# A change to a kernel

A Trainium2 kernel in raw Bass. Each change is traced through the code before it is run; then its result is given, and at the end why.

## The inputs

The reference program's inputs, by name, type and shape:

~~~text
x: float32 [8, 64, 256, 256]
L0_conv_weight_real: float32 [64, 64, 32, 32]
L0_conv_weight_imag: float32 [64, 64, 32, 32]
L1_conv_weight: float32 [64, 16, 3, 3]
L1_conv_bias: float32 [64]
L2_conv_kernel: float32 [7, 7]
L3_conv_w_in: float32 [384, 64]
L3_conv_w_dw: float32 [384, 1, 3, 3]
L3_conv_fft_filter: float32 [384, 1, 1, 8, 5]
L3_conv_w_out: float32 [64, 192]
~~~

## The kernel

This version passes the check below. Parts that the changes do not touch are left out, as marked.

~~~python
import numpy as np
import concourse.bass as bass
from concourse import mybir
from contextlib import ExitStack
FP32 = mybir.dt.float32
ALU = mybir.AluOpType
ACT = mybir.ActivationFunctionType
C, H, W = 64, 256, 256
P = 128
GROUPS = 32
MODES = 32
EPS = 1e-5
BANK = 512
CT = 8
# ... lines 15 to 23 left out
    def sbuf(self, name, shape):
        return self.stack.enter_context(self.nc.sbuf_tensor(f"{self.name}_{name}", shape, FP32))
    def psum(self, name, shape):
        return self.stack.enter_context(self.nc.psum_tensor(f"{self.name}_{name}", shape, FP32))
    def sem(self, name):
        return self.stack.enter_context(self.nc.semaphore(f"{self.name}_{name}"))
# ... lines 30 to 54 left out
        step = s.sem("step")
# ... lines 56 to 128 left out
def spectral_forward(nc, x, consts, moments, modes_in, B):
    K2 = 2 * MODES
    NX = 4
# ... lines 132 to 156 left out
            def load(b, t):
                for half in range(2):
                    src = x[b, t * CT:(t + 1) * CT, half * P:(half + 1) * P, :].rearrange("c h w -> h c w")
                    sp.dma_start(x_tile[t % NX][:, half, :, :], src).then_inc(x_loaded[t % NX], 16)
# ... lines 161 to 235 left out
def spectral_mix(nc, w_real, w_imag, stats_dram, modes_in, modes_out, B):
    MC = 4 * MODES
    NCH = MODES * MODES // MC
    MB = BANK // C
    NB = MC // MB
    with Stage(nc, "mix") as s:
        norm = s.sbuf("norm", [P, B, 2])
        scale = s.sbuf("scale", [P, 2, B])
# ... lines 244 to 250 left out
        step = s.sem("step")
# ... lines 252 to 348 left out
        y_stored = [s.sem(f"y_stored{i}") for i in range(4)]
# ... lines 350 to 362 left out
        def rows_of(t, b, i, dram):
            return dram[b * 2 + i, t * CT:(t + 1) * CT, :, :].rearrange("c (f h) w -> f h c w", f=2)
# ... lines 365 to 497 left out
DILATIONS = (1, 6, 12, 18)
GROUP = C // len(DILATIONS)
SLOTS = P // GROUP
RUN = SLOTS - 2
# ... lines 502 to 513 left out
    for i, (_, last) in enumerate(dilated_rows(d)):
        last = min(last, RUN)
# ... lines 516 to 527 left out
def dilated_conv(nc, x, y, taps_dram, bias_dram, stats_dram, slot_masks, moments, B):
    NG = len(DILATIONS)
    NX = 3
    PAIR = BANK // W
# ... lines 532 to 567 left out
    with Stage(nc, "dil") as s:
        raw = [s.sbuf(f"raw{i}", [P, LARGEST, W]) for i in range(NX)]
        normed = [s.sbuf(f"normed{i}", [P, LARGEST, W + 2 * MARGIN]) for i in range(NX)]
        taps = s.sbuf("taps", [P, NG, 3, P])
        bias = s.sbuf("bias", [P, NG])
# ... lines 573 to 577 left out
        ps = [s.psum(f"ps{i}", [P, PAIR, W]) for i in range(8)]
# ... lines 579 to 618 left out
            def load(b, c):
                for src, dst in transfers(x, b, c, loads):
                    sp.dma_start(dst, src).then_inc(loaded[c % NX], 16)
            def store(b, c):
                for dst, src in transfers(y, b, c, stores):
                    sp.dma_start(dst, src).then_inc(stored[c % NX], 16)
# ... lines 625 to 627 left out
            def image(b, first, last):
                for c in range(NC):
                    sp.wait_ge(out_ready, b * NC + c + 1)
                    store(b, c)
                    if c + AHEAD < NC or not last:
                        if c > 0:
                            sp.wait_ge(stored[(c - 1) % NX], finished(stores, b, c - 1))
                        elif not first:
                            sp.wait_ge(stored[NX - 1], finished(stores, b - 1, NC - 1))
                        if c + AHEAD < NC:
                            load(b, c + AHEAD)
                        else:
                            load(b + 1, c + AHEAD - NC)
# ... lines 641 to 653 left out
        def _(act):
            act.wait_ge(kinds_ready, 1)
            with act.Fori(0, B) as b:
                for c, (g, c0, c1) in enumerate(chunks):
# ... lines 658 to 662 left out
                    while j < c1:
# ... lines 664 to 667 left out
                        last = nc.scalar.activation(normed[i][:, j - c0:end - c0, MARGIN:MARGIN + W],
                                                    raw[i][:, j - c0:end - c0, :], ACT.Identity,
                                                    scale=scale[:, 0:1], bias=scale[:, 1:2])
# ... lines 671 to 694 left out
        def _(dve):
# ... lines 696 to 707 left out
            with dve.Fori(0, B) as b:
                m = 0
                for c, (g, c0, c1) in enumerate(chunks):
                    for _, j0, j1 in items[c]:
                        dve.wait_ge(item_done, b * NI + m + 1 + NI)
                        here = raw[c % NX][:, j0 - c0:j1 - c0, :]
# ... lines 714 to 731 left out
def dilated_constants():
    slot = np.arange(P) // GROUP
    pair = np.arange(P) % GROUP // 2
    first, last = np.meshgrid(np.arange(SLOTS), np.arange(SLOTS), indexing="ij")
# ... lines 736 to 738 left out
        for part, (j0, j1, last) in enumerate(dilated_parts(d)):
# ... lines 740 to 745 left out
def depthwise_mish(nc, x, y, consts, kernel_all, kernel_halo, stats_dram, moments, B):
    NS, NU = 4, 4
    UC = CT // 2
    HALO = (0, 32)
    with Stage(nc, "dw") as s:
# ... lines 751 to 753 left out
        edge = [s.sbuf(f"edge{i}", [P, CT, W]) for i in range(2)]
# ... lines 755 to 767 left out
        ps = [s.psum(f"ps{i}", [P, UC, W]) for i in range(NU)]
# ... lines 769 to 771 left out
        step = s.sem("step")
        x_loaded = [s.sem(f"x_loaded{i}") for i in range(NS)]
        y_stored = [s.sem(f"y_stored{i}") for i in range(NS)]
# ... lines 775 to 777 left out
        conv_done = s.sem("conv_done")
# ... lines 779 to 784 left out
        chain = s.sem("chain")
        unit_free = s.sem("unit_free")
        y_ready = s.sem("y_ready")
# ... lines 788 to 795 left out
        def rows_of(dram, b, t):
            return dram[b, t * CT:(t + 1) * CT, :, :].rearrange("c (f h) w -> f h c w", f=2)
# ... lines 798 to 805 left out
        def _(sp):
# ... lines 807 to 809 left out
            def load(b, t, first=False):
                n = t % NS
                if not first:
                    sp.wait_ge(y_stored[n], b * (32 * NT // NS) + 32 * (t // NS))
                for half in range(2):
                    sp.dma_start(x_tile[n][:, half, :, :], rows_of(x, b, t)[half]).then_inc(x_loaded[n], 16)
                sp.dma_start(norm[n][:, :, :], stats_dram[b, t * CT:(t + 1) * CT, :].partition_broadcast(P)
                             ).then_inc(x_loaded[n], 16)
# ... lines 818 to 820 left out
            def image(b, first, last):
                for t in range(NT):
                    sp.wait_ge(y_ready, b * NT + t + 1)
                    for half in range(2):
                        sp.dma_start(rows_of(y, b, t)[half], x_tile[t % NS][:, half, :, :]
                                     ).then_inc(y_stored[t % NS], 16)
                    nt = t + AHEAD
                    if nt < NT:
                        load(b, nt, first and nt < NS)
                    elif not last:
                        load(b + 1, nt - NT)
# ... lines 832 to 853 left out
        def _(act):
# ... lines 855 to 867 left out
            def image(b, first, last):
                for t in range(NT):
                    for u in range(NU):
                        at = b * (NT * NU) + t * NU + u
                        i = u % 2
                        act.wait_ge(cap_ready, at + 1)
                        nc.scalar.activation(power[i][:, :, :], capped[i][:, :, :], ACT.Exp).then_inc(exp_ready, 1)
                        act.wait_ge(denom_ready, at + 1)
                        nc.scalar.activation(recip[i][:, :, :], denom[i][:, :, :], ACT.Ln).then_inc(log_ready, 1)
                        act.wait_ge(log_ready, at + 1)
                        nc.scalar.activation(recip[i][:, :, :], recip[i][:, :, :], ACT.Exp, scale=-1.0
                                             ).then_inc(recip_ready, 1)
                        if u == 0 and t < NT - 1:
                            normalise(b, t + 1)
                        elif u == 0 and not last:
                            normalise(b + 1, 0)
# ... lines 884 to 908 left out
        def _(dve):
            done = [0]
            def chained(instruction):
                done[0] += 1
                instruction.then_inc(step, 1)
                dve.wait_ge(step, done[0])
# ... lines 915 to 934 left out
            nc.vector.sem_inc(unit_free, NU)
            mo = moments[:, :, :].rearrange("p (b g) k -> p b g k", b=B)
            with dve.Fori(0, B) as b:
                for t in range(NT):
# ... lines 939 to 942 left out
                    def cap(u):
                        at, _, _, i = place_of(u)
                        dve.wait_ge(conv_done, at + 1)
                        nc.vector.tensor_scalar(capped[i][:, :, :], ps[u][:, :, :], 20.0, None, ALU.min
                                                ).then_inc(cap_ready, 1)
                    def fraction(u):
# ... lines 949 to 951 left out
                        nc.vector.scalar_tensor_tensor(top, e, 2.0, e, ALU.add, ALU.mult).then_inc(numer_ready, 1)
                        dve.wait_ge(numer_ready, at + 1)
                        nc.vector.tensor_scalar(denom[i][:, :, :], top, 2.0, None, ALU.add).then_inc(denom_ready, 1)
                        nc.vector.tensor_tensor(top, ps[u][:, :, :], top, ALU.mult).then_inc(unit_free, 1)
                    def finish(u):
                        at, part, half, i = place_of(u)
                        c0 = part * UC
                        here = x_tile[n][:, half, c0:c0 + UC, :]
                        down, top, r = denom[i][:, :, :], numer[i][:, :, :], recip[i][:, :, :]
                        dve.wait_ge(recip_ready, at + 1)
                        nc.vector.tensor_tensor(down, down, r, ALU.mult).then_inc(chain, 1)
                        dve.wait_ge(chain, at * CH + 1)
                        nc.vector.scalar_tensor_tensor(down, down, 2.0, r, ALU.subtract, ALU.mult).then_inc(chain, 1)
                        dve.wait_ge(chain, at * CH + 2)
                        dve.wait_ge(unit_free, at + 1 + NU)
                        nc.vector.tensor_tensor(top, top, down, ALU.mult).then_inc(chain, 1)
                        dve.wait_ge(chain, at * CH + 3)
                        nc.vector.tensor_tensor(here, here, top, ALU.subtract).then_inc(summed, 1)
# ... lines 970 to 980 left out
                    last.then_inc(y_ready, 1)
                    dve.wait_ge(y_ready, b * NT + t + 1)
                    nc.vector.sem_inc(may_aggregate, 1)
# ... lines 984 to 992 left out
    for kw in range(KS):
# ... lines 994 to 998 left out
def mish_kernels(kernel):
    turned = kernel[::-1, ::-1]
    k_all = np.broadcast_to(turned.reshape(1, KS * KS), (P, KS * KS))
    k_halo = np.zeros((P, KS), kernel.dtype)
    for first in (0, 32):
        k_halo[first:first + KR * KS] = np.repeat(turned.T, KR, axis=0)
    return np.ascontiguousarray(k_all), k_halo
PATCH = 8
CIN = 384
def patch_filter_block(nc, x, y, consts, w_in, w_dw, filt, w_out, stats_dram, B):
    S = H // PATCH
    NB = 4
    HW_ = W // 2
# ... lines 1012 to 1028 stand in the diff
        ident32 = s.sbuf("ident32", [P, 32])
        to_freq = s.sbuf("to_freq", [P, PX])
        to_pixel = s.sbuf("to_pixel", [P, PX])
# ... lines 1032 to 1039 stand in the diff
        ps_y = s.psum("ps_y", [P, 2, BANK])
        ps_conv = s.psum("ps_conv", [P, 4, 2, W])
        consts_loaded = s.sem("consts_loaded")
# ... lines 1043 to 1097 stand in the diff
            v = dram[b].rearrange("c (q r) (k f w) -> q f c r k w", r=PATCH, k=2, f=2)
            return v[q, f]
        def rows_of(dram, b, q, parity):
            v = dram[b].rearrange("c (q r e) w -> q e c r w", e=2, r=PATCH // 2)
            return v[q, parity]
        def patches(i, k, ct, p):
            half = grid[i][:, ct, 1:PATCH + 1, 1 + k * HW_:1 + (k + 1) * HW_]
            return half.rearrange("p r (j a c) -> p a j r c", a=2, c=PATCH)[:, p]
        @block.sync
        def _(sp):
# ... lines 1108 to 1111 left out
            for f in range(2):
                hp = slice(f * C, (f + 1) * C)
                small += [(norm[hp, :, :], stats_dram.rearrange("b c k -> c b k")), (w_in_s[hp, :], w_in)]
            for dst, src in small:
                sp.dma_start(dst, src).then_inc(consts_loaded, 16)
            assert len(small) == NCONSTS
            sp.wait_ge(setup_ready, SETUPS)
            def load_in(b, q, i):
                v = x_in[i % NX]
# ... lines 1121 to 1138 stand in the diff
            def step(b, q, i, last):
# ... lines 1140 to 1158 stand in the diff
                    for i in range(NB):
                        step(b, j * NB + i, i, last)
                for q in range(S - tail, S):
                    step(b, q, q % NB, last)
            if B > 1:
# ... lines 1164 to 1171 stand in the diff
                nc.gpsimd.memset(grid[i][:, :, :, 0:1], 0.0)
                nc.gpsimd.memset(grid[i][:, :, :, W + 1:W + 2], 0.0)
            nc.gpsimd.memset(zero[:, :, :], 0.0).then_inc(setup_ready, 1)
        @block.tensor
        def _(pe):
# ... lines 1177 to 1180 left out
            def go():
                nc.tensor.sem_inc(may_start, 1)
            def turn():
# ... lines 1184 to 1189 left out
                last.then_inc(turned_done, 1)
            def transform():
                for k in range(2):
                    for j in range(NJ):
                        at = (k * NJ + j) * PX
                        for p in range(2):
                            for f in range(2):
# ... lines 1197 to 1199 left out
                                if k == 1 and j == NJ - 1:
                                    last.then_inc(spectrum_done, 1)
            def project(ps, k, j):
                for f in range(2):
                    nc.tensor.matmul(ps[:, f, 0:CIN],
                                     spectrum[f * C:(f + 1) * C, k, j, :, :].rearrange("p a b -> p (a b)"),
                                     w_in_s[f * C:(f + 1) * C, :], start=True, stop=True).then_inc(wide_done, 1)
            def invert(ps, k, ct):
                for f in range(2):
                    for j in range(NJ):
                        at = (f * NJ + j) * PX
                        for p in range(2):
                            for h in range(2):
# ... lines 1213 to 1216 left out
                                if f == 1 and j == NJ - 1:
                                    last.then_inc(grid_done, 1)
            def taps(i, ct):
                for t in range(TAPS):
                    kh, kw = divmod(t, 3)
                    for j in range(4):
                        for g in range(4):
                            gp, jp = slice(32 * g, 32 * g + 32), slice(32 * j, 32 * j + 32)
                            last = nc.tensor.matmul(ps_conv[jp, g, :, :], diag[gp, ct, t, :],
                                                    grid[i][gp, ct, 2 * j + kh:2 * j + kh + 2, kw:kw + W],
# ... lines 1227 to 1243 stand in the diff
                    n = number(made)
# ... lines 1245 to 1251 stand in the diff
                if made:
                    pe.wait_ge(wide_scaled, n * 2 + 1)
# ... lines 1254 to 1327 stand in the diff
        @block.scalar
        def _(act):
            act.wait_ge(consts_loaded, 16 * NCONSTS)
            act.wait_ge(setup_ready, SETUPS)
            def normalise(strip):
                b, q, i = strip
                m = number(strip)
                act.wait_ge(in_loaded[i % NX], 16 * S * b + q // NX * 32 + 32)
                if not (isinstance(m, int) and m == 0):
                    act.wait_ge(turned_done, m)
                nc.scalar.sem_inc(may_start, 1)
# ... lines 1339 to 1341 left out
                                     ).then_inc(normed_ready, 1)
            def turn_copy(strip):
                m = number(strip)
                act.wait_ge(turned_done, m + 1)
# ... lines 1346 to 1380 stand in the diff
                none = zero[:, :, :].broadcast_to([P, CTS, W])
                if edge(strip, 0):
                    last = nc.scalar.activation(rows(i, 0), none, ACT.Copy)
                else:
                    nc.scalar.activation(rows(i, 0), rows(before, PATCH), ACT.Copy)
                    last = nc.scalar.activation(rows(before, PATCH + 1), rows(i, 1), ACT.Copy)
                if edge(strip, S - 1):
# ... lines 1388 to 1403 stand in the diff
                    grid_copy(made, ps_x, 0, 0)
                    grid_copy(made, ps_y, 0, 1)
# ... lines 1406 to 1418 stand in the diff
                    grid_copy(made, ps_y, 1, 0)
                    grid_copy(made, ps_x, 1, 1)
                    grid_copy(made, ps_y, 1, 2)
                    halo_copies(made)
                if begun:
                    for j in range(NJ):
                        wide_copy(begun, ps_y if j % 2 else ps_x, 0, j)
            steps(act, step)
# ... lines 1427 to 1433 stand in the diff
            last.then_inc(setup_ready, 1)
# ... lines 1435 to 1529 stand in the diff
    r, c = np.meshgrid(np.arange(n), np.arange(n), indexing="ij")
    basis, spread = [], []
    for kx, ky in [(kx, ky) for ky in range(n // 2 + 1) for kx in range(n)]:
        own = ky in (0, n // 2)
# ... lines 1534 to 1537 left out
        gain = np.zeros((n, n // 2 + 1))
# ... lines 1539 to 1548 left out
def channel_order():
    h = CIN // 2
    return np.concatenate([np.r_[C * t:C * (t + 1), h + C * t:h + C * (t + 1)] for t in range(CIN // P)])
def projection_layouts(w_in, w_dw, filt, w_out):
    order = channel_order()
# ... lines 1554 to 1560 stand in the diff
        return nc.dram_tensor(name, shape, FP32, kind="Internal").ap()
    shape = [B, C, H, W]
    x1, x2, x3 = (scratch(f"x{i}", shape) for i in (1, 2, 3))
    stats = [scratch(f"norm{i}", [B, C, 2]) for i in range(4)]
# ... lines 1565 to 1585 left out
def kernel(x, L0_conv_weight_real, L0_conv_weight_imag, L1_conv_weight, L1_conv_bias, L2_conv_kernel,
# ... lines 1587 to 1589 left out
    B = x.shape[0]
    consts = {**constants(), **dilated_constants(), **mish_constants(), **patch_constants()}
    kernel_all, kernel_halo = mish_kernels(np.asarray(L2_conv_kernel))
    w_in, w_dw, filt, w_out = projection_layouts(*map(np.asarray, (L3_conv_w_in, L3_conv_w_dw, L3_conv_fft_filter,
# ... lines 1594 to 1609 left out
    build(nc, B, consts=const_aps, y=y, **ins)
    r = run_bass_kernel_spmd(nc, [{**arrays, **tables}], core_ids=[0])
    return r.results[0]["out_y"]
~~~

## The check

Each version is built for the chip and then run in the instruction-level simulator with its race detector on. The run must end, and the outputs must be finite and agree with the reference within bounds. A version can fail by a data race, a semaphore race, a deadlock, NaN or inf, wrong values, a read of memory that it has not written, or a refusal by the build. The simulator fills memory that was never written with NaN and refuses most reads of bytes that still belong to an earlier tile.

## Change 1, to the kernel above

~~~diff
--- before.py
+++ after.py
@@ -1012,17 +1012,22 @@
     PX = PATCH * PATCH
     NJ = 4
     CTS = CIN // P
+    PTS = CTS - 1
     TAPS = 9
+    CHAIN = TAPS - 1
+    HR = PATCH // 2
     NX = 2
     with Stage(nc, "l3") as s:
         x_in = [s.sbuf(f"x_in{i}", [P, PATCH, HW_]) for i in range(NX)]
-        x_res = [s.sbuf(f"x_res{i}", [P, PATCH // 2, W]) for i in range(NX)]
+        x_res = s.sbuf("x_res", [P, PATCH // 2, W])
         normed = s.sbuf("normed", [P, 2 * NJ * 2, PATCH, PATCH])
         grid = [s.sbuf(f"grid{i}", [P, CTS, PATCH + 2, W + 2]) for i in range(NB)]
         turned = s.sbuf("turned", [P, 2, NJ, P])
         spectrum = s.sbuf("spectrum", [P, 2, NJ, 2, PX])
         wide = [s.sbuf(f"wide{k}", [P, 2, NJ, CIN]) for k in range(2)]
-        gated = [s.sbuf(f"gated{t}", [P, 2, 2, W]) for t in range(CTS)]
+        gated = [[s.sbuf(f"gated{i}{t}", [P, 2, 2, W]) for t in range(PTS)] for i in range(2)]
+        acc = [s.sbuf(f"acc{h}", [P, HR, W]) for h in range(2)]
+        product = s.sbuf("product", [P, HR, W])
         norm = s.sbuf("norm", [P, B, 2])
         zero = s.sbuf("zero", [P, 1, 1])
         ident = s.sbuf("ident", [P, P])
@@ -1032,8 +1037,8 @@
         gain = s.sbuf("gain", [P, CIN])
         w_in_s = s.sbuf("w_in", [P, CIN])
         w_dw_s = s.sbuf("w_dw", [P, CTS, TAPS])
-        diag = s.sbuf("diag", [P, CTS, TAPS, 32])
-        w_out_s = s.sbuf("w_out", [P, 2 * CTS, C])
+        diag = s.sbuf("diag", [P, PTS, TAPS, 32])
+        w_out_s = s.sbuf("w_out", [P, 2 * PTS + 1, C])
         spread = x_in[0][0:40, 0, 0:P]
         filt_s = x_in[1][0:40, 0:3, :]
         ps_x = s.psum("ps_x", [P, 2, BANK])
@@ -1043,55 +1048,63 @@
         gain_done = s.sem("gain_done")
         setup_ready = s.sem("setup_ready")
         in_loaded = [s.sem(f"in_loaded{i}") for i in range(NX)]
-        res_loaded = [s.sem(f"res_loaded{i}") for i in range(NX)]
-        y_stored = [s.sem(f"y_stored{i}") for i in range(NX)]
+        res_loaded = s.sem("res_loaded")
+        y_stored = s.sem("y_stored")
         normed_ready = s.sem("normed_ready")
         may_start = s.sem("may_start")
         turned_done = s.sem("turned_done")
-        turned_act = s.sem("turned_act")
-        turned_dve = s.sem("turned_dve")
+        turned_ready = s.sem("turned_ready")
         spectrum_done = s.sem("spectrum_done")
-        spectrum_act = s.sem("spectrum_act")
-        spectrum_dve = s.sem("spectrum_dve")
+        spectrum_ready = s.sem("spectrum_ready")
         wide_done = s.sem("wide_done")
-        wide_act = s.sem("wide_act")
-        wide_dve = s.sem("wide_dve")
+        wide_ready = s.sem("wide_ready")
         wide_scaled = s.sem("wide_scaled")
         grid_done = s.sem("grid_done")
-        grid_act = s.sem("grid_act")
-        grid_dve = s.sem("grid_dve")
+        grid_ready = s.sem("grid_ready")
         halo_ready = s.sem("halo_ready")
         conv_done = s.sem("conv_done")
         gelu_ready = s.sem("gelu_ready")
         gate_ready = s.sem("gate_ready")
+        base_ready = s.sem("base_ready")
+        chain = s.sem("chain")
+        side_ready = s.sem("side_ready")
+        product_ready = s.sem("product_ready")
         out_done = s.sem("out_done")
         y_ready = s.sem("y_ready")
         block = s.block()
         WIDES, WIDE_TILES, GRIDS, GRID_TILES, SPECTRUM_TILES = 2 * NJ, 2, 2 * CTS, 4, 4
-        CONV_TILES, OUT_TILES, GELUS = 16, 8, 2 * CTS
+        CONV_TILES, OUT_TILES, GELUS = 16, 4, 2 * PTS
         NCONSTS, SETUPS = 12, 3
         def number(strip):
             return strip[0] * S + strip[1]
         def steps(eng, step):
-            step(None, None, (0, 0, 0))
-            step(None, (0, 0, 0), (0, 1, 1))
-            step(None, (0, 1, 1), (0, 2, 2))
-            def image(b, last):
+            step(None, None, None, (0, 0, 0))
+            step(None, None, (0, 0, 0), (0, 1, 1))
+            step(None, None, (0, 1, 1), (0, 2, 2))
+            def image(b, first, last):
                 def ahead(q, i, lead):
                     if isinstance(q, int) and q + lead >= S:
                         return None if last else (b + 1, q + lead - S, (i + lead) % NB)
                     return b, q + lead, (i + lead) % NB
-                with eng.Fori(0, S // NB - 1) as j:
+                def strip(q, i):
+                    before = None if first and isinstance(q, int) and q == 0 else (b, q - 1, (i - 1) % NB)
+                    step(before, (b, q, i), ahead(q, i, 2), ahead(q, i, 3))
+                if first:
                     for i in range(NB):
-                        q = j * NB + i
-                        step((b, q, i), ahead(q, i, 2), ahead(q, i, 3))
+                        strip(i, i)
+                with eng.Fori(1 if first else 0, S // NB - 1) as j:
+                    for i in range(NB):
+                        strip(j * NB + i, i)
                 for i in range(NB):
-                    q = S - NB + i
-                    step((b, q, i), ahead(q, i, 2), ahead(q, i, 3))
+                    strip(S - NB + i, i)
+                if last:
+                    step((b, S - 1, NB - 1), None, None, None)
+            image(0, True, B == 1)
+            if B > 2:
+                with eng.Fori(1, B - 1) as b:
+                    image(b, False, False)
             if B > 1:
-                with eng.Fori(0, B - 1) as b:
-                    image(b, False)
-            image(B - 1, True)
+                image(B - 1, False, True)
         def edge(strip, value):
             return isinstance(strip[1], int) and strip[1] == value
         def half_of(dram, b, q, f):
@@ -1121,18 +1134,15 @@
                 for f in range(2):
                     sp.dma_start(v[f * C:(f + 1) * C, :, :].rearrange("p r (k w) -> p r k w", k=2),
                                  half_of(x, b, q, f)).then_inc(in_loaded[i % NX], 16)
-            def load_res(b, q, i):
+            def load_res(b, q):
                 for e in range(2):
-                    sp.dma_start(x_res[i % NX][e * C:(e + 1) * C, :, :], rows_of(x, b, q, e)
-                                 ).then_inc(res_loaded[i % NX], 16)
-            def store(b, q, i):
+                    sp.dma_start(x_res[e * C:(e + 1) * C, :, :], rows_of(x, b, q, e)).then_inc(res_loaded, 16)
+            def store(b, q):
                 for e in range(2):
-                    sp.dma_start(rows_of(y, b, q, e), x_res[i % NX][e * C:(e + 1) * C, :, :]
-                                 ).then_inc(y_stored[i % NX], 16)
+                    sp.dma_start(rows_of(y, b, q, e), x_res[e * C:(e + 1) * C, :, :]).then_inc(y_stored, 16)
             for q in range(NX):
                 load_in(0, q, q)
-            for q in range(NX):
-                load_res(0, q, q)
+            load_res(0, 0)
             for q in range(NX, 5):
                 sp.wait_ge(normed_ready, q - NX + 1)
                 load_in(0, q, q)
@@ -1140,19 +1150,19 @@
                 n = b * S + q
                 def ahead(lead, load):
                     if not isinstance(q, int) or q + lead < S:
-                        load(b, q + lead, i + lead)
+                        load(b, q + lead)
                     elif not last:
-                        load(b + 1, q + lead - S, i + lead)
-                def next_in(*strip):
+                        load(b + 1, q + lead - S)
+                def next_in(b, q):
                     sp.wait_ge(normed_ready, n + 4)
-                    load_in(*strip)
-                def next_res(*strip):
-                    sp.wait_ge(y_stored[i % NX], 16 * b * S + q // NX * 32 + 32)
-                    load_res(*strip)
+                    load_in(b, q, i + 5)
+                def next_res(b, q):
+                    sp.wait_ge(y_stored, 32 * n + 32)
+                    load_res(b, q)
                 ahead(5, next_in)
                 sp.wait_ge(y_ready, n + 1)
-                store(b, q, i)
-                ahead(NX, next_res)
+                store(b, q)
+                ahead(1, next_res)
             def image(b, last):
                 tail = 2 * NB
                 with sp.Fori(0, (S - tail) // NB) as j:
@@ -1164,8 +1174,7 @@
                 with sp.Fori(0, B - 1) as b:
                     image(b, False)
             image(B - 1, True)
-            for i in range(NX):
-                sp.wait_ge(y_stored[i], 32 * (B * S // NX))
+            sp.wait_ge(y_stored, 32 * B * S)
         @block.gpsimd
         def _(pool):
             for i in range(NB):
@@ -1227,17 +1236,22 @@
                                                     start=(t == 0), stop=(t == TAPS - 1))
                             if t == TAPS - 1:
                                 last.then_inc(conv_done, 1)
-            def output():
-                for a in range(2 * CTS):
+            def output(i):
+                for a in range(2 * PTS):
                     for e in range(2):
                         for j in range(4):
                             jp = slice(32 * j, 32 * j + 32)
-                            last = nc.tensor.matmul(ps_conv[e * C:(e + 1) * C, j, 0, :], w_out_s[jp, a, :],
-                                                    gated[a // 2][jp, a % 2, e, :],
-                                                    start=(a == 0), stop=(a == 2 * CTS - 1))
-                            if a == 2 * CTS - 1:
+                            nc.tensor.matmul(ps_conv[e * C:(e + 1) * C, j, 0, :], w_out_s[jp, a, :],
+                                             gated[i % 2][a // 2][jp, a % 2, e, :], start=(a == 0), stop=False)
+                for r in range(2):
+                    for h in range(2):
+                        for e in range(2):
+                            hp = slice(h * C, (h + 1) * C)
+                            last = nc.tensor.matmul(ps_conv[e * C:(e + 1) * C, 2 * h + r, 0, :], w_out_s[hp, 2 * PTS, :],
+                                                    product[hp, 2 * r + e, :], start=False, stop=True)
+                            if r == 1:
                                 last.then_inc(out_done, 1)
-            def step(conv, made, begun):
+            def step(ended, conv, made, begun):
                 if conv:
                     q, ci = number(conv), conv[2]
                 if made:
@@ -1245,7 +1259,10 @@
                 if begun:
                     m = number(begun)
                 if conv:
-                    pe.wait_ge(y_ready, q)
+                    if not (isinstance(q, int) and q < 2):
+                        pe.wait_ge(y_ready, q - 1)
+                    elif q == 1:
+                        pe.wait_ge(gate_ready, PTS)
                     pe.wait_ge(halo_ready, q + (1 if edge(conv, S - 1) else 2))
                     go()
                     taps(ci, 0)
@@ -1254,74 +1271,62 @@
                     go()
                     invert(ps_x, 0, 0)
                     invert(ps_y, 0, 1)
-                    pe.wait_ge(grid_act, n * GRIDS + 1)
-                    pe.wait_ge(grid_dve, n * GRIDS + 1)
+                    pe.wait_ge(grid_ready, n * GRIDS + 1)
                     go()
                     invert(ps_x, 0, 2)
                 if begun:
                     pe.wait_ge(normed_ready, m + 1)
                     if made:
-                        pe.wait_ge(grid_act, n * GRIDS + 2)
-                        pe.wait_ge(grid_dve, n * GRIDS + 2)
+                        pe.wait_ge(grid_ready, n * GRIDS + 2)
                     go()
                     turn()
+                if made:
+                    pe.wait_ge(grid_ready, n * GRIDS + 3)
+                    go()
+                    project(ps_x, 1, 0)
+                    if begun:
+                        pe.wait_ge(turned_ready, m + 1)
+                        go()
+                    project(ps_y, 1, 1)
+                    for j in range(2, NJ):
+                        pe.wait_ge(wide_ready, n * WIDES + NJ + j - 1)
+                        go()
+                        project(ps_y if j % 2 else ps_x, 1, j)
                 if conv:
-                    pe.wait_ge(gate_ready, q * CTS + 1)
+                    pe.wait_ge(gate_ready, q * PTS + 1)
                     go()
                     taps(ci, 1)
                 if made:
-                    pe.wait_ge(grid_act, n * GRIDS + 3)
-                    pe.wait_ge(grid_dve, n * GRIDS + 3)
-                    go()
-                    project(ps_x, 1, 0)
-                    if begun:
-                        pe.wait_ge(turned_act, m + 1)
-                        pe.wait_ge(turned_dve, m + 1)
-                        go()
-                    project(ps_y, 1, 1)
-                    for j in range(2, NJ):
-                        pe.wait_ge(wide_act, n * WIDES + NJ + j - 1)
-                        pe.wait_ge(wide_dve, n * WIDES + NJ + j - 1)
-                        go()
-                        project(ps_y if j % 2 else ps_x, 1, j)
-                if conv:
-                    pe.wait_ge(gate_ready, q * CTS + 2)
-                    go()
-                    taps(ci, 2)
-                if made:
                     pe.wait_ge(wide_scaled, n * 2 + 2)
                 if begun:
-                    pe.wait_ge(turned_act, m + 1)
-                    pe.wait_ge(turned_dve, m + 1)
+                    pe.wait_ge(turned_ready, m + 1)
                     go()
                     transform()
                 if made:
                     go()
                     invert(ps_y, 1, 0)
                     if begun:
-                        pe.wait_ge(spectrum_act, m + 1)
-                        pe.wait_ge(spectrum_dve, m + 1)
+                        pe.wait_ge(spectrum_ready, m + 1)
                         go()
                     invert(ps_x, 1, 1)
-                    pe.wait_ge(grid_act, n * GRIDS + 4)
-                    pe.wait_ge(grid_dve, n * GRIDS + 4)
+                    pe.wait_ge(grid_ready, n * GRIDS + 4)
                     go()
                     invert(ps_y, 1, 2)
-                if conv:
-                    pe.wait_ge(gate_ready, q * CTS + 3)
+                if ended:
+                    a = number(ended)
+                    if conv:
+                        pe.wait_ge(gate_ready, q * PTS + 2)
+                    pe.wait_ge(product_ready, 2 * a + 2)
                     go()
-                    output()
+                    output(ended[2])
                 if begun:
                     for j in range(NJ):
                         if j >= 2:
-                            pe.wait_ge(wide_act, m * WIDES + j - 1)
-                            pe.wait_ge(wide_dve, m * WIDES + j - 1)
+                            pe.wait_ge(wide_ready, m * WIDES + j - 1)
                         elif made:
-                            pe.wait_ge(grid_act, n * GRIDS + 5 + j)
-                            pe.wait_ge(grid_dve, n * GRIDS + 5 + j)
+                            pe.wait_ge(grid_ready, n * GRIDS + 5 + j)
                         else:
-                            pe.wait_ge(spectrum_act, m + 1)
-                            pe.wait_ge(spectrum_dve, m + 1)
+                            pe.wait_ge(spectrum_ready, m + 1)
                         go()
                         project(ps_y if j % 2 else ps_x, 0, j)
             steps(pe, step)
@@ -1346,35 +1351,38 @@
                 if not (isinstance(m, int) and m == 0):
                     act.wait_ge(spectrum_done, m * SPECTRUM_TILES)
                 nc.scalar.sem_inc(may_start, 1)
-                nc.scalar.activation(turned[:, 0, :, :], ps_y[:, 0, :].rearrange("p (j c) -> p j c", j=NJ), ACT.Copy
-                                     ).then_inc(turned_act, 1)
+                nc.scalar.activation(turned[:, :, :, :], ps_y[:, :, :].rearrange("p k (j c) -> p k j c", j=NJ), ACT.Copy
+                                     ).then_inc(turned_ready, 1)
             def spectrum_copy(strip):
                 m = number(strip)
                 act.wait_ge(spectrum_done, (m + 1) * SPECTRUM_TILES)
                 if not (isinstance(m, int) and m == 0):
                     act.wait_ge(wide_done, m * (WIDES * WIDE_TILES))
                 nc.scalar.sem_inc(may_start, 1)
-                nc.scalar.activation(spectrum[:, :, :, 0, :],
-                                     ps_x[:, 0, :].rearrange("p (k j b) -> p k j b", k=2, j=NJ), ACT.Copy
-                                     ).then_inc(spectrum_act, 1)
+                nc.scalar.activation(spectrum[:, :, :, :, :].rearrange("p k j a b -> p a (k j) b"),
+                                     ps_x[:, :, :].rearrange("p a (j b) -> p a j b", b=PX), ACT.Copy
+                                     ).then_inc(spectrum_ready, 1)
             def wide_copy(strip, ps, k, j):
                 n = number(strip)
                 act.wait_ge(wide_done, (n * WIDES + k * NJ + j + 1) * WIDE_TILES)
                 if j == 0 and not (isinstance(n, int) and n == 0):
                     act.wait_ge(grid_done, ((n - 1) * GRIDS + (k + 1) * CTS) * GRID_TILES)
                 nc.scalar.sem_inc(may_start, 1)
-                nc.scalar.activation(wide[k][:, 0, j, :], ps[:, 0, 0:CIN], ACT.Copy).then_inc(wide_act, 1)
+                nc.scalar.activation(wide[k][:, :, j, :], ps[:, :, 0:CIN], ACT.Copy).then_inc(wide_ready, 1)
             def grid_copy(strip, ps, k, ct):
                 n, i = number(strip), strip[2]
+                if k + ct == 0 and not (isinstance(n, int) and n < NB):
+                    act.wait_ge(chain, (n - NB + 1) * (2 * CHAIN))
                 act.wait_ge(grid_done, (n * GRIDS + k * CTS + ct + 1) * GRID_TILES)
                 nc.scalar.sem_inc(may_start, 1)
-                nc.scalar.activation(patches(i, k, ct, 0), ps[:, 0, :].rearrange("p (j r c) -> p j r c", r=PATCH, c=PATCH),
-                                     ACT.Copy).then_inc(grid_act, 1)
+                for p in range(2):
+                    last = nc.scalar.activation(patches(i, k, ct, p),
+                                                ps[:, p, :].rearrange("p (j r c) -> p j r c", r=PATCH, c=PATCH), ACT.Copy)
+                last.then_inc(grid_ready, 1)
             def halo_copies(strip):
                 n, i = number(strip), strip[2]
                 before = (i - 1) % NB
-                act.wait_ge(grid_act, (n + 1) * GRIDS)
-                act.wait_ge(grid_dve, (n + 1) * GRIDS)
+                act.wait_ge(grid_ready, (n + 1) * GRIDS)
                 nc.scalar.sem_inc(may_start, 1)
                 def rows(g, r):
                     return grid[g][:, :, r, 1:W + 1]
@@ -1388,16 +1396,40 @@
                     last = nc.scalar.activation(rows(i, PATCH + 1), none, ACT.Copy)
                 last.then_inc(halo_ready, 1)
             def gelu(strip, ct):
-                q = number(strip)
-                if not (isinstance(q, int) and q == 0):
-                    act.wait_ge(out_done, q * OUT_TILES)
-                act.wait_ge(conv_done, (q * CTS + ct + 1) * CONV_TILES)
+                q, i = number(strip), strip[2]
+                if not (isinstance(q, int) and q < 2):
+                    act.wait_ge(out_done, (q - 1) * OUT_TILES)
+                act.wait_ge(conv_done, (q * PTS + ct + 1) * CONV_TILES)
                 nc.scalar.sem_inc(may_start, 1)
                 for a in range(2):
-                    nc.scalar.activation(gated[ct][:, a, :, :], ps_conv[:, a, :, :], ACT.Gelu).then_inc(gelu_ready, 1)
-            def step(conv, made, begun):
+                    nc.scalar.activation(gated[i % 2][ct][:, a, :, :], ps_conv[:, a, :, :], ACT.Gelu
+                                         ).then_inc(gelu_ready, 1)
+            def base(strip, h):
+                a, i = number(strip), strip[2]
+                kh, kw = divmod(TAPS - 1, 3)
+                if not (isinstance(a, int) and a == 0):
+                    act.wait_ge(product_ready, 2 * a + h - 1)
+                act.wait_ge(halo_ready, a + (1 if edge(strip, S - 1) else 2))
+                nc.scalar.sem_inc(may_start, 1)
+                nc.scalar.activation(acc[h][:, :, :], grid[i][:, PTS, h * HR + kh:h * HR + kh + HR, kw:kw + W], ACT.Identity,
+                                     scale=w_dw_s[:, PTS, TAPS - 1:TAPS], bias=zero[:, 0, :]).then_inc(base_ready, 1)
+            def side_gelu(strip, h):
+                a = number(strip)
+                if h == 0 and not (isinstance(a, int) and a == 0):
+                    act.wait_ge(out_done, a * OUT_TILES)
+                act.wait_ge(chain, (2 * a + h + 1) * CHAIN)
+                nc.scalar.sem_inc(may_start, 1)
+                if h == 0:
+                    nc.scalar.activation(acc[0][0:C, :, :], acc[0][0:C, :, :], ACT.Gelu)
+                    last = nc.scalar.activation(product[0:C, :, :], acc[0][C:P, :, :], ACT.Copy)
+                else:
+                    last = nc.scalar.activation(product[C:P, :, :], acc[1][0:C, :, :], ACT.Gelu)
+                last.then_inc(side_ready, 1)
+            def step(ended, conv, made, begun):
                 if begun:
                     normalise(begun)
+                if ended:
+                    base(ended, 1)
                 if conv:
                     gelu(conv, 0)
                 if made:
@@ -1406,13 +1438,15 @@
                     grid_copy(made, ps_x, 0, 2)
                 if begun:
                     turn_copy(begun)
-                if conv:
-                    gelu(conv, 1)
                 if made:
                     for j in range(NJ):
                         wide_copy(made, ps_y if j % 2 else ps_x, 1, j)
+                if ended:
+                    side_gelu(ended, 0)
+                    side_gelu(ended, 1)
                 if conv:
-                    gelu(conv, 2)
+                    base(conv, 0)
+                    gelu(conv, 1)
                 if begun:
                     spectrum_copy(begun)
                 if made:
@@ -1427,7 +1461,7 @@
         @block.vector
         def _(dve):
             dve.wait_ge(consts_loaded, 16 * NCONSTS)
-            for ct in range(CTS):
+            for ct in range(PTS):
                 for t in range(TAPS):
                     last = nc.vector.tensor_scalar(diag[:, ct, t, :], ident32[:, :], w_dw_s[:, ct, t:t + 1], None,
                                                    ALU.mult)
@@ -1435,95 +1469,70 @@
             dve.wait_ge(gain_done, 1)
             nc.vector.tensor_copy(gain[:, :], ps_x[:, 0, 0:CIN]).then_inc(setup_ready, 1)
             dve.wait_ge(setup_ready, SETUPS)
-            def turn_copy(strip):
-                m = number(strip)
-                dve.wait_ge(turned_done, m + 1)
-                if not (isinstance(m, int) and m == 0):
-                    dve.wait_ge(spectrum_done, m * SPECTRUM_TILES)
+            def scale(strip, k):
+                n = number(strip)
+                dve.wait_ge(wide_ready, n * WIDES + (k + 1) * NJ)
+                for f in range(2):
+                    last = nc.vector.tensor_tensor(wide[k][:, f, :, :], wide[k][:, f, :, :],
+                                                   gain[:, :].unsqueeze(1).broadcast_to([P, NJ, CIN]), ALU.mult)
+                last.then_inc(wide_scaled, 1)
+            def gate(strip, ct):
+                q, i = number(strip), strip[2]
+                for a in range(2):
+                    here = gated[i % 2][ct][:, a, :, :]
+                    dve.wait_ge(gelu_ready, q * GELUS + 2 * ct + a + 1)
+                    last = nc.vector.tensor_tensor(here, here, ps_conv[:, 2 + a, :, :], ALU.mult)
+                last.then_inc(gate_ready, 1)
+            def tap(strip, h, t):
+                a, i = number(strip), strip[2]
+                kh, kw = divmod(t, 3)
+                if t == 0:
+                    dve.wait_ge(base_ready, 2 * a + h + 1)
+                else:
+                    dve.wait_ge(chain, (2 * a + h) * CHAIN + t)
+                nc.vector.scalar_tensor_tensor(acc[h][:, :, :], grid[i][:, PTS, h * HR + kh:h * HR + kh + HR, kw:kw + W],
+                                               w_dw_s[:, PTS, t:t + 1], acc[h][:, :, :], ALU.mult, ALU.add
+                                               ).then_inc(chain, 1)
+            def multiply(strip, h):
+                a = number(strip)
+                hp = slice(h * C, (h + 1) * C)
+                dve.wait_ge(side_ready, 2 * a + h + 1)
+                nc.vector.tensor_tensor(product[hp, :, :], product[hp, :, :], acc[h][hp, :, :], ALU.mult
+                                        ).then_inc(product_ready, 1)
+            def add_x(strip):
+                n = number(strip)
+                dve.wait_ge(res_loaded, 32 * n + 32)
+                dve.wait_ge(out_done, (n + 1) * OUT_TILES)
                 nc.vector.sem_inc(may_start, 1)
-                nc.vector.tensor_copy(turned[:, 1, :, :], ps_y[:, 1, :].rearrange("p (j c) -> p j c", j=NJ)
-                                      ).then_inc(turned_dve, 1)
-            def spectrum_copy(strip):
-                m = number(strip)
-                dve.wait_ge(spectrum_done, (m + 1) * SPECTRUM_TILES)
-                if not (isinstance(m, int) and m == 0):
-                    dve.wait_ge(wide_done, m * (WIDES * WIDE_TILES))
-                nc.vector.sem_inc(may_start, 1)
-                nc.vector.tensor_copy(spectrum[:, :, :, 1, :],
-                                      ps_x[:, 1, :].rearrange("p (k j b) -> p k j b", k=2, j=NJ)
-                                      ).then_inc(spectrum_dve, 1)
-            def wide_scale(strip, ps, k, j):
-                n = number(strip)
-                dve.wait_ge(wide_done, (n * WIDES + k * NJ + j + 1) * WIDE_TILES)
-                if j == 0 and not (isinstance(n, int) and n == 0):
-                    dve.wait_ge(grid_done, ((n - 1) * GRIDS + (k + 1) * CTS) * GRID_TILES)
-                nc.vector.sem_inc(may_start, 1)
-                nc.vector.tensor_tensor(wide[k][:, 1, j, :], ps[:, 1, 0:CIN], gain[:, :], ALU.mult
-                                        ).then_inc(wide_dve, 1)
-            def scale_copied(strip, k):
-                n = number(strip)
-                dve.wait_ge(wide_act, n * WIDES + (k + 1) * NJ)
-                dve.wait_ge(wide_dve, n * WIDES + (k + 1) * NJ)
-                nc.vector.sem_inc(may_start, 1)
-                nc.vector.tensor_tensor(wide[k][:, 0, :, :], wide[k][:, 0, :, :],
-                                        gain[:, :].unsqueeze(1).broadcast_to([P, NJ, CIN]), ALU.mult
-                                        ).then_inc(wide_scaled, 1)
-            def grid_copy(strip, ps, k, ct):
-                n, i = number(strip), strip[2]
-                dve.wait_ge(grid_done, (n * GRIDS + k * CTS + ct + 1) * GRID_TILES)
-                nc.vector.sem_inc(may_start, 1)
-                nc.vector.tensor_copy(patches(i, k, ct, 1), ps[:, 1, :].rearrange("p (j r c) -> p j r c", r=PATCH, c=PATCH)
-                                      ).then_inc(grid_dve, 1)
-            def gate(strip, ct, a):
-                q = number(strip)
-                dve.wait_ge(gelu_ready, q * GELUS + 2 * ct + a + 1)
-                last = nc.vector.tensor_tensor(gated[ct][:, a, :, :], gated[ct][:, a, :, :],
-                                               ps_conv[:, 2 + a, :, :], ALU.mult)
-                if a == 1:
-                    last.then_inc(gate_ready, 1)
-            def add_x(strip):
-                b, q, i = strip
-                dve.wait_ge(res_loaded[i % NX], 16 * S * b + q // NX * 32 + 32)
-                dve.wait_ge(out_done, (number(strip) + 1) * OUT_TILES)
-                nc.vector.sem_inc(may_start, 1)
-                nc.vector.tensor_tensor(x_res[i % NX][:, :, :], ps_conv[:, :, 0, :], x_res[i % NX][:, :, :], ALU.add
+                nc.vector.tensor_tensor(x_res[:, :, :], ps_conv[:, :, 0, :], x_res[:, :, :], ALU.add
                                         ).then_inc(y_ready, 1)
-            def step(conv, made, begun):
+            def step(ended, conv, made, begun):
+                if made:
+                    scale(made, 0)
+                if ended:
+                    for t in range(5, CHAIN):
+                        tap(ended, 0, t)
+                    for t in range(0, 2):
+                        tap(ended, 1, t)
                 if conv:
-                    gate(conv, 0, 0)
+                    gate(conv, 0)
+                if ended:
+                    for t in range(2, 7):
+                        tap(ended, 1, t)
                 if made:
-                    grid_copy(made, ps_x, 0, 0)
+                    scale(made, 1)
+                if ended:
+                    tap(ended, 1, 7)
+                    multiply(ended, 0)
+                    multiply(ended, 1)
                 if conv:
-                    gate(conv, 0, 1)
-                if made:
-                    grid_copy(made, ps_y, 0, 1)
-                    grid_copy(made, ps_x, 0, 2)
-                if begun:
-                    turn_copy(begun)
-                for j in range(NJ):
-                    if made:
-                        wide_scale(made, ps_y if j % 2 else ps_x, 1, j)
-                    if conv and j < 2:
-                        gate(conv, 1, j)
-                if made:
-                    scale_copied(made, 1)
+                    gate(conv, 1)
+                    for t in range(0, 4):
+                        tap(conv, 0, t)
+                if ended:
+                    add_x(ended)
                 if conv:
-                    gate(conv, 2, 0)
-                if begun:
-                    spectrum_copy(begun)
-                if conv:
-                    gate(conv, 2, 1)
-                if made:
-                    grid_copy(made, ps_y, 1, 0)
-                    grid_copy(made, ps_x, 1, 1)
-                    grid_copy(made, ps_y, 1, 2)
-                for j in range(NJ):
-                    if begun:
-                        wide_scale(begun, ps_y if j % 2 else ps_x, 0, j)
-                    if conv and j == 1:
-                        add_x(conv)
-                if begun:
-                    scale_copied(begun, 0)
+                    tap(conv, 0, 4)
             steps(dve, step)
 def patch_constants():
     n = PATCH
@@ -1554,7 +1563,8 @@
     w_in = np.ascontiguousarray(w_in[order].T)
     w_dw = np.ascontiguousarray(w_dw.reshape(CIN, 9)[order].reshape(CIN // P, P, 9).transpose(1, 0, 2))
     filt = np.ascontiguousarray(filt.reshape(CIN, 40)[order].T)
-    w_out = np.tile(w_out.T.reshape(CIN // 64, 32, C).transpose(1, 0, 2), (4, 1, 1))
+    first = np.tile(w_out.T[0:P].reshape(4, 32, C).transpose(1, 0, 2), (4, 1, 1))
+    w_out = np.concatenate([first, np.tile(w_out.T[P:CIN // 2], (2, 1))[:, None, :]], 1)
     return w_in, w_dw, filt, np.ascontiguousarray(w_out)
 def build(nc, B, x, w_real, w_imag, dil_taps, dil_bias, kernel_all, kernel_halo, w_in, w_dw, filt, w_out, consts, y):
     def scratch(name, shape):
~~~

### Trace

1. Hunks in order.
   - Allocations: `x_res` single; `gated` becomes 2 by 2 tiles; `acc[0..1]` and `product` are new; `diag` shrinks to PTS=2; `w_out_s` is [P,5,C].
   - Semaphores: the act/dve pairs merge into `*_ready`; `base_ready`, `chain`, `side_ready`, `product_ready` are new; OUT_TILES=4, GELUS=4.
   - `steps` gains `ended` (strip k-1) beside conv k, made k+2, begun k+3.
   - SP: one residual slot. PE: `output(i)` with 64-row product matmuls, reordered step. ACT: all per-strip PSUM copies, `base`, `side_gelu`. DVE: `scale`, `gate`, `tap`, `multiply`, `add_x`. Host: `w_out` layout.

2. Space, bytes per partition: x_in 8192, x_res 4096, normed 4096, grid 4·3·10·258·4=123840, turned 4096, spectrum 4096, wide 24576, gated 16384, acc 8192, product 4096. That is 201664. Adding zero 4, ident 512, ident32 128, to_freq and to_pixel 512, gain 1536, w_in 1536, w_dw 108, diag 2304, w_out 1280 gives 209584, plus norm 8B. The Trainium skill's SBUF page gives about 208 KiB usable, 212992. About 3.4 KB remains. Whether `moments` stays allocated during this stage is decided by left-out lines. The printed tensors fit.

3. Layout of the third channel tile. `base` and `tap` compute acc[h] for rows 4h..4h+3 over 128 channels. For h=0, product[0:64] is copied from acc[0][64:128] and multiplied by gelu(acc[0][0:64]). For h=1, product[64:128] is gelu(acc[1][0:64]) times acc[1][64:128]. DVE operands share start partition 0 or 64, so no input pair straddles quadrants.
   - The matmul puts `product[hp, 2*r+e]` into bank 2h+r, partitions e·64. The image row is 4h+2r+e; `x_res` index 2h+r with parity e names the same row.
   - `w_out_s[hp, 2*PTS, :]` holds w_out.T[128:192] in both halves. Index a in 0..3 holds channels 32a..32a+31, matching `gated[..][a // 2]`, slot a%2. Values agree.

4. Accumulation. `start=(a == 0)` clears one bank over the two quadrants of e; the other e uses other quadrants. Later matmuls, including `start=False, stop=True`, add to set bits. Each e, bank has exactly one closing matmul. `out_done` fires at r==1 for h, e: 4 = OUT_TILES. Could different row tiles collide in a bank? Bank j first takes rows 32j..; then banks 0,1 take rows 0-63 and banks 2,3 rows 64-127. These tiles contain the earlier rows of the same bank, but they are 64-row tiles against 32-row ones, and the PSUM page reports the collision for different row tiles of one tiling mode. The TensorE page says MATMULs start and complete in order.

5. `chain` counting. DVE in step k runs strip k-1 h0 taps 5-7, h1 taps 0-1, 2-6, 7, then strip k h0 taps 0-3, 4. This is exactly order (2a+h)·8+t, so `dve.wait_ge(chain, (2 * a + h) * CHAIN + t)` names the preceding tap. For t=0, `base_ready` 2a+h+1 matches ACT order: base(0,0), then base(0,1), base(1,0). Only DVE raises chain and only ACT raises base_ready; no count is ambiguous.

6. Reuse of acc and product. `base(conv,0)` waits `product_ready, 2 * a + h - 1` = 2a-1, the previous strip's h0 multiply. `base(ended,1)` waits 2a, the previous h1. At a=0 both buffers are fresh. `side_gelu(.,0)` waits out_done 4a, so all matmuls of strip a-1 have read product; h=1 follows on ACT. The h0 gelu precedes the copy that carries side_ready, and ACT is FIFO. Closed.

7. Grid reuse. For made n≥4, `act.wait_ge(chain, (n - NB + 1) * (2 * CHAIN))`: n=4 waits 16, all of strip 0, finished in step 1 while the wait stands in step 2. ACT's earlier `gelu` waits cover the PE taps. Does base read halo row 9 too early? `halo_ready` a+2 covers the next strip's copy. For symbolic ended (b,-1) the edge test is false and the wait is a+2; the next image's strip 0 was made two steps before, so it is met.

8. Gated and ps_conv. `gelu` waits out_done 4(q-1): q=2 waits 4, strip 0's output, the last user of that parity. Taps at q≥2 wait y_ready q-1, add_x of q-2; at q=1 gate_ready 2 suffices, since no output has run. Output waits gate_ready 2q+2. In the final step conv is None: could output overwrite banks add_x(S-2) still reads? It waits `product_ready, 2 * a + 2`, raised by the final multiplies after that add_x on DVE's strict FIFO. Closed.

9. ps_x and ps_y. Strip n's wide copies count 8n+1..4 (k=0), then 8n+5..8. Scaling waits for four, so `wide_scaled` lets PE reuse both tiles. Turn waits grid_ready 6n+2; project(ps_x) waits 6n+3; invert(ps_x,1,1) waits spectrum_ready; projects j=0,1 wait 6n+5 and 6n+6. Each tile's whole two-bank copy precedes PE's next write. Spectrum's (k j) merge is uniform: k stride is four j strides. Copies need at most three free dimensions.

10. Deadlock, middle step k. PE inverts need `scale(made,0)`, DVE's first item, fed by the previous step's wide copies. ACT's base(k-1,1) needs only past events; DVE taps then need it. scale(made,1) needs ACT wide copies, which need PE projections and no later DVE work. ACT side_gelu h1 needs tap 7, whose only prior blocker is scale(made,1). multiply follows side_gelu; base(k,0) follows multiply h0; gelu(k,1) follows PE taps1, needing gate(k,0). Output needs gate(k,1) and the multiplies; add_x needs output. No arrow returns. Prologue and final steps drop whole links consistently.

11. SP. At strip n it waits normed_ready n+4 (step n), y_ready n+1 (step n+1), stores, waits y_stored 32n+32, then loads residual n+1, wanted in step n+2. load_in n+5 is wanted in step n+2 and issued once step n-1's SP work is done. Both DMAs of each batch are awaited in full, so counts do not mix. The end waits 32·B·S.

12. Weighing: the riskiest new access is grid_copy overwriting a slot DVE taps read; the `chain` wait closes it. The tight SBUF total and 64-row matmuls over 32-row ones are the residual doubts. No certain fault was found; the forecast is a pass.

Verdict before the run: it passes the check (chance of passing: 82 in 100).

### Result

The version passed the check. It also gave the right result on a Trainium2 chip.

## Why change 1 passed

A near version failed with a data race:

~~~text
PsumBankConflict: PSUM bank conflict (core 0): PE WRITE(l3_ps_conv) and the earlier DVE READ(l3_ps_conv) both use PSUM bank 6, partitions 0-31, and nothing orders them: the earlier instruction is DVE instruction #6962 and engine PE is only synchronized with DVE instructions through #6961.
Prior Instruction I-33287 : DVE TensorTensor wait:S[l3_gelu_ready]>=3 out=[dt.float32@l3_gated01_set:[[1024, 128], [1, 512]]] in=[dt.float32@l3_gated01_set:[[1024, 128], [1, 512]], dt.float32@l3_ps_conv_set+1024:[[2048, 128], [1, 512]]] op=AluOpType.mult 
[cut]
~~~

From that version to this one:

~~~diff
--- before.py
+++ after.py
@@ -1262,4 +1262,6 @@
                     if not (isinstance(q, int) and q < 2):
                         pe.wait_ge(y_ready, q - 1)
+                    elif q == 1:
+                        pe.wait_ge(gate_ready, PTS)
                     pe.wait_ge(halo_ready, q + (1 if edge(conv, S - 1) else 2))
                     go()
~~~

The tightest place is the start of strip 1's convolution. In a normal step PE ends its use of `ps_conv` with `output(ended[2])`, behind `pe.wait_ge(gate_ready, q * PTS + 2)`. In strip 0's step `ended` is None, so that wait and that output are absent. From q = 2 on, `pe.wait_ge(y_ready, q - 1)` awaits `add_x` of strip q-2, which DVE issues after `gate(conv, 1)` of strip q-1. Strip 1 has no such `add_x` before it.

`elif q == 1: pe.wait_ge(gate_ready, PTS)` fills the gap: both gates of strip 0 have then read the banks.

The near version lacks just these lines. Its message names a DVE read waiting `l3_gelu_ready` >= 3 on `l3_gated01`. By 0 * 4 + 2 * 1 + 0 + 1 = 3 that is `gate` of strip 0, ct 1, a = 0, reading `ps_conv[:, 2, :, :]` (offset 1024 floats, two banks in). PE is ordered only through #6961, the read is #6962. The PE instruction is cut off; it is likely `taps(ci, 0)` of strip 1 at j = 0, g = 2.

The rule is in the message, and the Trainium skill's PSUM page states it too: two engines must not touch one bank and quadrant unordered.

The trace in hindsight. The forecast was right. Step 8 decided it: "at q=1 gate_ready 2 suffices, since no output has run" names the very line that the near version lacks, and PTS = 2 agrees.

Step 10 is false in "tap 7, whose only prior blocker is scale(made,1)": `gate(conv, 0)` also stands ahead on DVE and waits `gelu_ready` up to 4q + 2. That gelu comes early on ACT, after `taps(ci, 0)`, so no cycle forms.

The space sum, 209584 bytes plus 8B, recounts. Its doubt about `moments` rested on left-out lines; the successful build settles it for the tested B. The 64-row matmuls over 32-row ones passed in the simulator, and the chip run also gave the right result.

To carry over. When a change delays a pipeline stage by one step, check the first steps, where the delayed stage is absent, for each PSUM read whose ordering came from that stage's waits. Here strip 1 needed its own wait on the gates of strip 0.
